# A change to a kernel

A Trainium2 kernel in Tile. Each change is traced through the code before it is run; then its result is given, and at the end why.

## The inputs

From the reference program:

~~~python
kernel_name = 'mk_xattn_seq_d4_seqx_r4_0c6d8c'
~~~

The reference program's inputs, by name, type and shape:

~~~text
x: float32 [2, 1024, 256]
ctx_1024: float32 [2, 77, 256]
mask_1xS2_bf0: bool [1, 77]
L0_xattn_norm1_scale: float32 [256]
L0_xattn_norm2_scale: float32 [256]
L0_xattn_Wq: float32 [256, 256]
L0_xattn_bq: float32 [256]
L0_xattn_Wk: float32 [256, 256]
L0_xattn_bk: float32 [256]
L0_xattn_Wv: float32 [256, 256]
L0_xattn_bv: float32 [256]
L0_xattn_Wz: float32 [256, 256]
L0_xattn_bz: float32 [256]
L0_xattn_Wgz: float32 [256, 256]
L0_xattn_bgz: float32 [256]
L0_xattn_Wgh: float32 [256, 256]
L0_xattn_bgh: float32 [256]
L0_xattn_Wg1: float32 [256, 64]
L0_xattn_bg1: float32 [64]
L0_xattn_Wg2: float32 [64, 256]
L0_xattn_bg2: float32 [256]
L0_xattn_Wgc1: float32 [256, 64]
L0_xattn_bgc1: float32 [64]
L0_xattn_Wgc2: float32 [64, 256]
L0_xattn_bgc2: float32 [256]
L0_xattn_Awq: float32 [256, 256]
L0_xattn_abq: float32 [256]
L0_xattn_Awk: float32 [256, 256]
L0_xattn_abk: float32 [256]
L0_xattn_Awv: float32 [256, 256]
L0_xattn_abv: float32 [256]
L0_xattn_Awo: float32 [256, 256]
L0_xattn_abo: float32 [256]
L0_xattn_Wf1: float32 [256, 1024]
L0_xattn_bf1: float32 [1024]
L0_xattn_Wf2: float32 [1024, 256]
L0_xattn_bf2: float32 [256]
L1_xattn_norm1_w: float32 [256]
L1_xattn_norm1_b: float32 [256]
L1_xattn_norm2_w: float32 [256]
L1_xattn_norm2_b: float32 [256]
L1_xattn_norm3_w: float32 [256]
L1_xattn_norm3_b: float32 [256]
L1_xattn_gamma1: float32 [256]
L1_xattn_gamma2: float32 [256]
L1_xattn_fc1_w: float32 [4, 256]
L1_xattn_fc1_b: float32 [4]
L1_xattn_fc2_w: float32 [256, 4]
L1_xattn_fc2_b: float32 [256]
L2_xattn_Wq: float32 [256, 256]
L2_xattn_bq: float32 [256]
L2_xattn_Wk: float32 [256, 256]
L2_xattn_bk: float32 [256]
L2_xattn_Wv: float32 [256, 256]
L2_xattn_bv: float32 [256]
L2_xattn_Wo: float32 [256, 256]
L2_xattn_ln_gamma: float32 [256]
L2_xattn_ln_beta: float32 [256]
L3_xattn_m_norm_w: float32 [256]
L3_xattn_in_proj_w: float32 [256, 1288]
L3_xattn_conv_w: float32 [768, 4]
L3_xattn_conv_b: float32 [768]
L3_xattn_dt_bias: float32 [8]
L3_xattn_A_log: float32 [8]
L3_xattn_D_skip: float32 [8]
L3_xattn_gnorm_w: float32 [512]
L3_xattn_out_proj_w: float32 [512, 256]
L3_xattn_ca_ln_w: float32 [256]
L3_xattn_ca_ln_b: float32 [256]
L3_xattn_Wq: float32 [256, 256]
L3_xattn_Wk: float32 [256, 256]
L3_xattn_Wv: float32 [256, 256]
L3_xattn_Wo: float32 [256, 256]
~~~

## The kernel

This version passes the check below. Parts that the changes do not touch are left out, as marked.

~~~python
import math
from contextlib import ExitStack
import concourse.bass as bass
import concourse.tile as tile
from concourse import mybir
from concourse._compat import with_exitstack
from concourse.masks import make_identity
F32 = mybir.dt.float32
U8 = mybir.dt.uint8
AF = mybir.ActivationFunctionType
ALU = mybir.AluOpType
AX = mybir.AxisListType
PSUM = bass.MemoryType.PSUM
P = 128
B = 2
T = 1024
D = 256
M = 77
NB = T // P
NG = B * NB
FF = 1024
DI = 512
NS = 128
HM = 8
GELU_C = math.sqrt(2.0 / math.pi)
VECS = [
# ... lines 27 to 30 left out
ROWS = [
# ... lines 32 to 34 left out
]
def _offsets(items):
    at, n = {}, 0
    for name, size in items:
        at[name] = (n, size)
        n += size
    return at, n
VOFF, NV = _offsets(VECS)
ROFF = [_offsets(r) for r in ROWS]
def bc(ap, axis, n):
    ap = ap.unsqueeze(axis)
    shape = list(ap.shape)
    shape[axis] = n
    return ap.to_broadcast(shape)
@with_exitstack
def tile_xattn_stack(ctx: ExitStack, tc: tile.TileContext, io):
    nc = tc.nc
    const = ctx.enter_context(tc.tile_pool(name="const", bufs=1))
    small = ctx.enter_context(tc.tile_pool(name="small", bufs=4))
    ident = const.tile([P, P], F32, name="ident")
    make_identity(nc, ident)
    onesrow = const.tile([1, B * P], F32, name="onesrow")
    nc.gpsimd.memset(onesrow, 1.0)
    neghalf = const.tile([P, NG], F32, name="neghalf")
    nc.gpsimd.memset(neghalf, -0.5)
    def head_mask(hd, name):
        n = P // hd
        m = const.tile([P, n], F32, name=name)
        nc.gpsimd.memset(m, 1.0)
        nc.gpsimd.affine_select(
            out=m, in_=m, pattern=[[-hd, n]], compare_op=ALU.is_ge, fill=0.0, base=0, channel_multiplier=1
        )
        nc.gpsimd.affine_select(
            out=m, in_=m, pattern=[[hd, n]], compare_op=ALU.is_ge, fill=0.0, base=hd - 1, channel_multiplier=-1
        )
        return m
    hmask = {32: head_mask(32, "hmask32"), 16: head_mask(16, "hmask16")}
    vec = const.tile([P, NV], F32, name="vec")
    nc.sync.dma_start(out=vec, in_=io["vecs"])
    def col(name, i=0):
        return vec[:, VOFF[name][0] + i : VOFF[name][0] + i + 1]
    rows = {}
    def load_rows(pool, i):
        at, n = ROFF[i]
        r = pool.tile([P, n], F32, name=f"rows{i}")
        nc.gpsimd.dma_start(out=r, in_=io[f"rows{i}"].to_broadcast([P, n]))
        for name, (o, size) in at.items():
            rows[name] = r[:, o : o + size]
    def row(name, p=P):
        return rows[name][:p]
    def weight(pool, name, k, n, eng=None):
        w = pool.tile([P, k, n], F32, name="w_" + name)
        (eng or nc.sync).dma_start(out=w, in_=io[name].rearrange("(k p) n -> p k n", p=P))
        return w
    X = const.tile([P, NG, D], F32, name="X")
    ctxT = const.tile([P, 2, B * M], F32, name="ctxT")
    hpre = const.tile([P, NG, 4], F32, name="hpre")
    def rsqrt(src, scale, eps, p, n, tag):
        v = small.tile([p, n], F32, name="rv_" + tag)
        nc.vector.tensor_scalar(v, src, scale, eps, ALU.mult, ALU.add)
        r = small.tile([p, n], F32, name="rr_" + tag)
        nc.gpsimd.tensor_tensor(r, v, neghalf[:p, :n], ALU.pow)
        return r
    def rms(x, n, width, eps, tag, scratch):
        ss = small.tile([P, n], F32, name="ss_" + tag)
        for i in range(n):
            nc.scalar.activation(scratch[:, i], x[:, i], AF.Square, accum_out=ss[:, i : i + 1])
        return rsqrt(ss, 1.0 / width, eps, P, n, tag)
    def layernorm(out, x, n, w, b, p, tag, tmp_pool):
        mv = small.tile([p, n, 2], F32, name="mv_" + tag)
        for i in range(n):
            st = small.tile([p, 6], F32, name="st_" + tag)
            nc.vector.bn_stats(st, x[:, i])
            nc.vector.bn_aggr(mv[:, i], st)
        rstd = rsqrt(mv[:, :, 1], 1.0, 1e-5, p, n, tag)
        nmr = small.tile([p, n], F32, name="nm_" + tag)
        nc.vector.scalar_tensor_tensor(nmr, mv[:, :, 0], -1.0, rstd, ALU.mult, ALU.mult)
        y = tmp_pool.tile([p, n, D], F32, name="lny_" + tag)
        for i in range(n):
            nc.vector.tensor_scalar(
                y[:, i], x[:, i], rstd[:, i : i + 1], nmr[:, i : i + 1], ALU.mult, ALU.add
            )
        nc.gpsimd.tensor_tensor(y, y, bc(w, 1, n), ALU.mult)
        nc.gpsimd.tensor_tensor(out, y, bc(b, 1, n), ALU.add)
    def keys_values(pool, ps, Wk, kb, Wv, vb, hd, tag):
        ng = D // hd // 4
        kT = pool.tile([P, 2, B, M], F32, name="kT_" + tag)
        kp = ps.tile([P, 2, B * M], F32, name="ps")
        for c in range(2):
            for k in range(2):
                nc.tensor.matmul(
                    kp[:, c], Wk[:, k, c * P : (c + 1) * P], ctxT[:, k], start=(k == 0), stop=(k == 1)
                )
        for c in range(2):
            flat = kT[:, c].rearrange("p b m -> p (b m)")
            if kb is None:
                nc.scalar.copy(flat, kp[:, c])
            else:
                nc.scalar.activation(flat, kp[:, c], AF.Identity, bias=col(kb, c))
        kbd = pool.tile([P, ng, B, 4, M], F32, name="kbd_" + tag)
        per_chunk = P // hd
        for g in range(ng):
            c, lo = divmod(4 * g, per_chunk)
            for b in range(B):
                nc.gpsimd.tensor_tensor(
                    kbd[:, g, b], bc(kT[:, c, b], 1, 4), bc(hmask[hd][:, lo : lo + 4], 2, M), ALU.mult
                )
        vp = ps.tile([P, B, D], F32, name="ps")
        for b in range(B):
            for k in range(2):
                nc.tensor.matmul(
                    vp[:M, b], ctxT[:, k, b * M : (b + 1) * M], Wv[:, k], start=(k == 0), stop=(k == 1)
                )
        vh = pool.tile([M, B, D], F32, name="vh_" + tag)
        if vb is None:
            nc.vector.tensor_copy(vh, vp[:M])
        else:
            nc.vector.tensor_tensor(vh, vp[:M], bc(row(vb, M), 1, B), ALU.add)
        return kbd, vh
    def attention(pool, ps, wide, lhsT, kv, b, hd, scale, mask=None):
        kbd, vh = kv
        nh = D // hd
        o_ps = ps.tile([P, nh, hd], F32, name="ps")
        rs = small.tile([P, nh], F32, name="att_rs")
        for gp in range(nh // 8):
            sc = wide.tile([P, 2, 512], F32, name="wide")
            for g in range(2):
                grp = 2 * gp + g
                nc.tensor.matmul(
                    sc[:, g, : 4 * M],
                    lhsT(4 * grp * hd // P),
                    kbd[:, grp, b].rearrange("p h m -> p (h m)"),
                    start=True,
                    stop=True,
                )
            s4 = sc[:, :, : 4 * M].rearrange("p g (h m) -> p g h m", m=M)
            es = pool.tile([P, 2, 4, M], F32, name="att_es")
            if mask is not None:
                keep, drop = mask
                es8 = es.rearrange("p g h m -> p (g h) m")
                for g in range(2):
                    nc.vector.tensor_tensor(es[:, g], s4[:, g], bc(keep, 1, 4), ALU.mult)
                nc.gpsimd.tensor_tensor(es8, es8, bc(drop, 1, 8), ALU.add)
                s4 = es
            mx = small.tile([P, 2, 4], F32, name="att_mx")
            nc.vector.tensor_reduce(mx, s4, AX.X, ALU.max)
            nc.vector.tensor_tensor(es, s4, bc(mx, 3, M), ALU.subtract)
            ef = es.rearrange("p g h m -> p (g h m)")
            nc.scalar.activation(ef, ef, AF.Exp, scale=(scale if mask is None else 1.0))
            sm = small.tile([P, 8], F32, name="att_sm")
            nc.vector.tensor_reduce(sm, es.rearrange("p g h m -> p (g h) m"), AX.X, ALU.add)
            nc.vector.reciprocal(rs[:, 8 * gp : 8 * gp + 8], sm)
            for g in range(2):
                pT = ps.tile([P, 4, P], F32, name="ps")
                for h in range(4):
                    nc.tensor.transpose(pT[:M, h], es[:, g, h], ident)
                pS = pool.tile([M, 4, P], F32, name="att_pS")
                nc.scalar.copy(pS, pT[:M])
                for h in range(4):
                    head = 8 * gp + 4 * g + h
                    nc.tensor.matmul(
                        o_ps[:, head],
                        pS[:, h],
                        vh[:, b, head * hd : (head + 1) * hd],
                        start=True,
                        stop=True,
                    )
        o = pool.tile([P, nh, hd], F32, name="att_o")
        nc.vector.tensor_tensor(o, o_ps, bc(rs, 2, hd), ALU.mult)
        of = o.rearrange("p h e -> p (h e)")
        oT_ps = ps.tile([P, 2, P], F32, name="ps")
        for k in range(2):
            nc.tensor.transpose(oT_ps[:, k], of[:, k * P : (k + 1) * P], ident)
        oT = pool.tile([P, 2, P], F32, name="att_oT")
        nc.scalar.copy(oT, oT_ps)
        return oT
    with ExitStack() as pa:
        w0 = pa.enter_context(tc.tile_pool(name="w0", bufs=1))
        wk2 = pa.enter_context(tc.tile_pool(name="wk2", bufs=2))
        wk1 = pa.enter_context(tc.tile_pool(name="wk1", bufs=1))
        step = pa.enter_context(tc.tile_pool(name="step", bufs=3))
        ps = pa.enter_context(tc.tile_pool(name="ps0", bufs=4, space=PSUM))
        wide = pa.enter_context(tc.tile_pool(name="wide0", bufs=1, space=PSUM))
        psz = pa.enter_context(tc.tile_pool(name="psz", bufs=2, space=PSUM))
        xb0 = wk2.tile([P, B, D], F32, name="xb", bufs=3)
        nc.sync.dma_start(out=xb0, in_=io["x"][:, 0:P, :].rearrange("b t d -> t b d"))
        ctx_t = w0.tile([M, B, D], F32, name="ctx_t")
# ... lines 222 to 224 left out
        Wk = weight(w0, "Wk", 2, D)
        Wg1 = w0.tile([P, 2, P], F32, name="Wg1")
        nc.gpsimd.memset(Wg1, 0.0)
        nc.sync.dma_start(out=Wg1[:, :, 0:64], in_=io["Wg1"].rearrange("(k p) n -> p k n", p=P))
        Wgc1 = w0.tile([P, 2, P], F32, name="Wgc1")
        nc.gpsimd.memset(Wgc1, 0.0)
        nc.sync.dma_start(out=Wgc1[:, :, 64:128], in_=io["Wgc1"].rearrange("(k p) n -> p k n", p=P))
        Wg2 = w0.tile([P, D], F32, name="Wg2")
        nc.gpsimd.memset(Wg2, 0.0)
        nc.sync.dma_start(out=Wg2[0:64], in_=io["Wg2"])
        Wgc2 = w0.tile([P, D], F32, name="Wgc2")
# ... lines 236 to 239 left out
        bgrow = w0.tile([1, 2 * D], F32, name="bgrow")
# ... lines 241 to 243 left out
        Awk = weight(w0, "Awk", 2, D)
        Awv = weight(w0, "Awv", 2, D)
        Awo = weight(w0, "Awo", 2, D)
        Wv = weight(w0, "Wv", 2, D)
        Wf1 = weight(w0, "Wf1", 2, FF)
        Wf2 = weight(w0, "Wf2", 8, D)
        fc1 = w0.tile([P, 2, 4], F32, name="fc1")
        nc.sync.dma_start(out=fc1, in_=io["fc1T"].rearrange("(k p) n -> p k n", p=P))
        hb = w0.tile([P, 6], F32, name="hb")
# ... lines 253 to 257 left out
        xbias = w0.tile([P, D], F32, name="xbias")
        nc.vector.scalar_tensor_tensor(xbias, row("bv"), 0.1, row("abo"), ALU.mult, ALU.add)
        gsum = w0.tile([1, D], F32, name="gsum")
        nc.vector.tensor_tensor(gsum, bgrow[:, 0:D], bgrow[:, D : 2 * D], ALU.add)
        def pre(j, xb):
            xn = wk1.tile([P, B, D], F32, name="xn")
# ... lines 264 to 266 left out
            tp = ps.tile([P, 2, B, P], F32, name="ps")
# ... lines 268 to 270 left out
            xnT = wk2.tile([P, 2, P, B], F32, name="xnT", bufs=3)
# ... lines 272 to 275 left out
            def project(W, src):
                pp = ps.tile([P, 2, P, B], F32, name="ps")
                for c in range(2):
                    for k in range(2):
                        nc.tensor.matmul(
                            pp[:, c], W[:, k, c * P : (c + 1) * P], src[:, k], start=(k == 0), stop=(k == 1)
                        )
                return pp
            zp = project(Wz, xnT)
            z = wk1.tile([P, 2, P, B], F32, name="z")
            hz = wk2.tile([P, P, 2, B], F32, name="hz")
# ... lines 287 to 291 left out
            kt = wk1.tile([P, 2, P, B], F32, name="kt")
            for c in range(2):
                nc.scalar.activation(kt[:, c], kp[:, c], AF.Identity, bias=col("bk", c))
            zg = psz.tile([P, P, 2, B], F32, name="zg")
# ... lines 296 to 306 left out
            gp = ps.tile([P, P * B], F32, name="ps")
# ... lines 308 to 310 left out
            u = wk1.tile([P, P * B], F32, name="gu")
            nc.scalar.activation(u, gp, AF.Identity, bias=col("bg"))
            gl = gelu2(u, P * B, "g")
            g1 = wk2.tile([P, P, 2, B], F32, name="g1")
            th = []
            for i, W in enumerate((Wg2, Wgc2)):
                sp = ps.tile([P, 2, P, B], F32, name="ps")
                tt = wk1.tile([P, P, 2, B], F32, name=f"th{i}")
# ... lines 319 to 331 left out
            q = wk1.tile([P, 2, P, B], F32, name="q")
# ... lines 333 to 335 left out
            qh = wk2.tile([P, 2, P, B], F32, name="qh", bufs=3)
# ... lines 337 to 339 left out
        def gelu2(u, n, tag):
            w = wk2.tile([P, n], F32, name="gw_" + tag)
            nc.scalar.activation(w, u, AF.Square)
            nc.vector.tensor_scalar(w, w, 0.044715, 1.0, ALU.mult, ALU.add)
            nc.gpsimd.tensor_tensor(w, w, u, ALU.mult)
            nc.scalar.activation(w, w, AF.Tanh, scale=GELU_C)
            nc.vector.scalar_tensor_tensor(w, w, 1.0, u, ALU.add, ALU.mult)
            return w
        def scan(h, h_prev, hz, g1, zg):
            for t in range(P):
# ... lines 350 to 355 left out
                d = step.tile([P, 2, B], F32, name="sd")
                r = step.tile([P, 2, B], F32, name="sr")
                th = step.tile([P, 2, B], F32, name="sth")
                m = step.tile([P, 2, B], F32, name="sm")
# ... lines 360 to 366 left out
        cp = ps.tile([P, 2, B, M], F32, name="ps")
# ... lines 368 to 372 left out
        kv0 = keys_values(w0, ps, Awk, "abk", Awv, "abv", 32, "0")
        nxT = w0.tile([P, 2, B, M], F32, name="nxT")
        nf = w0.tile([M, B, 4], F32, name="nf")
        with tc.tile_pool(name="kw", bufs=1) as kw:
            nx = kw.tile([M, B, D], F32, name="nx")
            layernorm(nx, ctx_t, B, row("n1w", M), row("n1b", M), M, "c", kw)
            nxT_ps = ps.tile([P, 2, B, M], F32, name="ps")
            for k in range(2):
# ... lines 381 to 383 left out
            nf_ps = ps.tile([P, B, 4], F32, name="ps")
# ... lines 385 to 388 left out
        def post(j, xb, xnT, h, qh):
            xp = wk1.tile([P, B, D], F32, name="xp")
            nc.gpsimd.tensor_tensor(xp, xb, bc(xbias, 1, B), ALU.add)
            xr = wk2.tile([P, B, D], F32, name="xr")
            for b in range(B):
                oT = attention(
                    wk2, ps, wide, lambda c, b=b: qh[:, c, :, b], kv0, b, 32, 1.0 / math.sqrt(32.0)
                )
                cps = ps.tile([P, D], F32, name="ps")
# ... lines 398 to 407 left out
            xn = wk1.tile([P, B, D], F32, name="xn2")
# ... lines 409 to 411 left out
            tp = ps.tile([P, 2, B, P], F32, name="ps")
# ... lines 413 to 415 left out
            xT = wk1.tile([P, 2, B, P], F32, name="x2T")
            for k in range(2):
                nc.scalar.activation(xT[:, k], tp[:, k], AF.Copy, scale=col("n2", k))
            gT = wk1.tile([P, 4, 2, B, P], F32, name="gT")
            for f2 in range(4):
                fp = ps.tile([P, 2, B * P], F32, name="ps")
# ... lines 422 to 428 left out
                u = wk2.tile([P, 2, B * P], F32, name="fu")
# ... lines 430 to 433 left out
                w = wk2.tile([P, 2 * B * P], F32, name="fw")
# ... lines 435 to 440 left out
            for b in range(B):
                op = ps.tile([P, D], F32, name="ps")
# ... lines 443 to 447 left out
            tq = ps.tile([P, 2, B, P], F32, name="ps")
# ... lines 449 to 451 left out
            nT = wk1.tile([P, 2, B, P], F32, name="nT")
            nc.scalar.copy(nT, tq)
            sc = ps.tile([P, B, M], F32, name="ps")
# ... lines 455 to 457 left out
            mx = small.tile([P, B], F32, name="c_mx")
            nc.vector.tensor_reduce(mx, sc, AX.X, ALU.max)
            es = wk1.tile([P, B, M], F32, name="c_es")
            nc.vector.tensor_tensor(es, sc, bc(mx, 2, M), ALU.subtract)
            nc.scalar.activation(es, es, AF.Exp, scale=1.0 / 16.0)
            sm = small.tile([P, B], F32, name="c_sm")
            nc.vector.tensor_reduce(sm, es, AX.X, ALU.add)
            rs = small.tile([P, B], F32, name="c_rs")
            nc.vector.reciprocal(rs, sm)
            pT = ps.tile([P, B, P], F32, name="ps")
            for b in range(B):
                nc.tensor.transpose(pT[:M, b], es[:, b], ident)
            pS = wk1.tile([M, B, P], F32, name="c_pS")
            nc.scalar.copy(pS, pT[:M])
            hp = ps.tile([P, B, 4], F32, name="ps")
# ... lines 473 to 478 left out
        h_prev = w0.tile([P, 2, B], F32, name="h0")
# ... lines 480 to 482 left out
        for j in range(NB):
            xb, xnT, hz, g1, zg, qh = cur
            h = wk2.tile([P, P, 2, B], F32, name="h")
            with tc.high_priority():
                h_prev = scan(h, h_prev, hz, g1, zg)
            if j + 1 < NB:
                xn_ = wk2.tile([P, B, D], F32, name="xb", bufs=3)
# ... lines 490 to 497 left out
    w3 = ctx.enter_context(tc.tile_pool(name="w3", bufs=1))
# ... lines 499 to 501 left out
    Wq3 = weight(w3, "L3Wq", 2, D, nc.gpsimd)
    Wo3 = weight(w3, "L3Wo", 2, D, nc.gpsimd)
    Wk3 = weight(w3, "L3Wk", 2, D, nc.gpsimd)
    Wv3 = weight(w3, "L3Wv", 2, D, nc.gpsimd)
    for k in range(4):
        nc.gpsimd.tensor_scalar(Wout[:, k], Wout[:, k], col("gn", k), None, ALU.mult)
    with ExitStack() as pb:
        w1 = pb.enter_context(tc.tile_pool(name="w1", bufs=1))
        wk2 = pb.enter_context(tc.tile_pool(name="wkb", bufs=2))
        ps = pb.enter_context(tc.tile_pool(name="psb", bufs=4, space=PSUM))
        wide = pb.enter_context(tc.tile_pool(name="wideb", bufs=2, space=PSUM))
        kv3 = keys_values(w3, ps, Wk3, None, Wv3, None, 32, "3")
        load_rows(w1, 1)
        fc2 = w1.tile([5, D], F32, name="fc2")
        nc.sync.dma_start(out=fc2, in_=io["fc2a"])
        Wq2 = weight(w1, "L2Wq", 2, D)
        Wo2 = weight(w1, "L2Wo", 2, D)
        kv2 = keys_values(
            w1, ps, weight(w1, "L2Wk", 2, D), "k2b", weight(w1, "L2Wv", 2, D), "v2b", 16, "2"
        )
        hg = w1.tile([P, NG, 5], F32, name="hg")
        nc.vector.memset(hg, 1.0)
        nc.scalar.activation(hg[:, :, 0:4], hpre, AF.Gelu)
        hT = w1.tile([5, NG, P], F32, name="hT")
        for q4 in range(NG // 4):
            tp = ps.tile([P, 4, P], F32, name="ps")
            for i in range(4):
                nc.tensor.transpose(tp[:5, i], hg[:, 4 * q4 + i], ident)
            nc.vector.tensor_copy(hT[:, 4 * q4 : 4 * q4 + 4], tp[:5])
        cross = w1.tile([P, NG, D], F32, name="cross")
        ncr = w1.tile([P, NG, D], F32, name="ncr")
        ncT = w1.tile([P, 2, NG, P], F32, name="ncT")
        for g in range(0, NG, 2):
            cp = ps.tile([P, 2, D], F32, name="ps")
            for i in range(2):
                nc.tensor.matmul(cp[:, i], hT[:, g + i], fc2, start=True, stop=True)
            nc.scalar.copy(cross[:, g : g + 2], cp)
            layernorm(ncr[:, g : g + 2], cross[:, g : g + 2], 2, row("n3w"), row("n3b"), P, "n", wk2)
            tp = ps.tile([P, 2, 2, P], F32, name="ps")
# ... lines 541 to 544 left out
        def self_attention(g):
            b = g // NB
            sc = wide.tile([P, 2, 512], F32, name="wide")
            for half in range(2):
                for k in range(2):
                    lo = b * NB + half * 4
                    nc.tensor.matmul(
                        sc[:, half], ncT[:, k, g], ncT[:, k, lo : lo + 4].rearrange("p g t -> p (g t)"),
                        start=(k == 0), stop=(k == 1),
                    )
            scf = sc.rearrange("p a n -> p (a n)")
            mx = small.tile([P, 1], F32, name="s_mx")
            nc.vector.tensor_reduce(mx, scf, AX.X, ALU.max)
            nm = small.tile([P, 1], F32, name="s_nm")
            nc.vector.tensor_scalar(nm, mx, -1.0 / 16.0, None, ALU.mult)
            es = wk2.tile([P, NB, P], F32, name="s_es")
            sm = small.tile([P, 1], F32, name="s_sm")
            nc.scalar.activation(
                es.rearrange("p g t -> p (g t)"), scf, AF.Exp, scale=1.0 / 16.0, bias=nm, accum_out=sm
            )
            rs = small.tile([P, 1], F32, name="s_rs")
            nc.vector.reciprocal(rs, sm)
            pS = wk2.tile([P, NB, P], F32, name="s_pS")
            for half in range(2):
                pT = ps.tile([P, 4, P], F32, name="ps")
                for i in range(4):
                    nc.tensor.transpose(pT[:, i], es[:, 4 * half + i], ident)
                if half == 0:
                    nc.scalar.copy(pS[:, 0:4], pT)
                else:
                    nc.vector.tensor_copy(pS[:, 4:8], pT)
            op = ps.tile([P, D], F32, name="ps")
            for kt in range(NB):
                nc.tensor.matmul(op, pS[:, kt], ncr[:, b * NB + kt], start=(kt == 0), stop=(kt == NB - 1))
            a = wk2.tile([P, D], F32, name="s_a")
            nc.vector.scalar_tensor_tensor(a, op, rs, row("ga1"), ALU.mult, ALU.mult)
            nc.gpsimd.tensor_tensor(a, a, cross[:, g], ALU.add)
            nc.gpsimd.tensor_tensor(a, a, row("ga2"), ALU.mult)
            nc.gpsimd.tensor_tensor(X[:, g], X[:, g], a, ALU.add)
        def channels(src, k_scale, g0, dst):
            for k in range(2):
                tp = ps.tile([P, 4, P], F32, name="ps")
                for i in range(4):
                    nc.tensor.transpose(tp[:, i], src(g0 + i)[:, k * P : (k + 1) * P], ident)
                if k_scale is not None:
                    nc.scalar.activation(dst[:, k], tp, AF.Copy, scale=col(k_scale, k))
                elif k == 0:
                    nc.scalar.copy(dst[:, k], tp)
                else:
                    nc.vector.tensor_copy(dst[:, k], tp)
        def layer2(g0):
            xT = wk2.tile([P, 2, 4, P], F32, name="l2xT")
            channels(lambda g: X[:, g], None, g0, xT)
            qT = wk2.tile([P, 2, 4, P], F32, name="l2qT")
            for c in range(2):
                qp = ps.tile([P, 4 * P], F32, name="ps")
                for k in range(2):
                    nc.tensor.matmul(
                        qp, Wq2[:, k, c * P : (c + 1) * P], xT[:, k].rearrange("p g t -> p (g t)"),
                        start=(k == 0), stop=(k == 1),
                    )
                nc.scalar.activation(
                    qT[:, c].rearrange("p g t -> p (g t)"), qp, AF.Identity, bias=col("q2b", c)
                )
            for i in range(4):
                g = g0 + i
                oT = attention(wk2, ps, wide, lambda c, i=i: qT[:, c, i], kv2, g // NB, 16, 0.25)
                op = ps.tile([P, D], F32, name="ps")
                for k in range(2):
                    nc.tensor.matmul(op, oT[:, k], Wo2[:, k], start=(k == 0), stop=(k == 1))
                xa = wk2.tile([P, 1, D], F32, name="l2x")
                nc.vector.tensor_tensor(xa[:, 0], op, X[:, g], ALU.add)
                layernorm(X[:, g : g + 1], xa, 1, row("ln2g"), row("ln2b"), P, "l2", wk2)
        for g in range(NG):
            self_attention(g)
            if g % 4 == 3:
                layer2(g - 3)
    with ExitStack() as pc:
        big = pc.enter_context(tc.tile_pool(name="big", bufs=1))
        tri = big.tile([P, P], F32, name="tri")
# ... lines 625 to 628 left out
        low = big.tile([P, P], F32, name="low")
# ... lines 630 to 633 left out
        ones = big.tile([P, P], F32, name="ones")
        nc.gpsimd.memset(ones, 1.0)
        mu8 = big.tile([P, M], U8, name="mu8")
        nc.sync.dma_start(out=mu8, in_=io["mask"].to_broadcast([P, M]))
        drop = big.tile([P, M], F32, name="drop")
        keep = big.tile([P, M], F32, name="keep")
        att_scale = 1.0 / math.sqrt(32.0)
# ... lines 641 to 643 left out
        conv = big.tile([P, 6, B, T], F32, name="conv")
        sz = big.tile([P, NG, DI], F32, name="sz")
        dt = big.tile([P, NG, HM], F32, name="dt")
        adt = big.tile([P, NG, HM], F32, name="adt")
        ecum = big.tile([P, NG, HM], F32, name="ecum")
        etot = big.tile([P, NG, HM], F32, name="etot")
        eend = big.tile([P, NG, HM], F32, name="eend")
        flat = lambda t: t.rearrange("p g h -> p (g h)")
        with ExitStack() as pd:
            wkc = pd.enter_context(tc.tile_pool(name="wkc", bufs=2))
            ps = pd.enter_context(tc.tile_pool(name="psc", bufs=7, space=PSUM))
            ps1 = pd.enter_context(tc.tile_pool(name="psd", bufs=1, space=PSUM))
            dtp = ps1.tile([P, NG, HM], F32, name="dtp")
            for b in range(B):
                xT = wkc.tile([P, 2, NB, P], F32, name="mxT", bufs=1)
                for h4 in range(2):
                    g0 = b * NB + 4 * h4
                    xn = wkc.tile([P, 4, D], F32, name="mxn")
# ... lines 662 to 664 left out
                    for k in range(2):
                        tp = ps.tile([P, 4, P], F32, name="ps")
# ... lines 667 to 669 left out
                for ct in range(6):
                    xpad = wkc.tile([P, 3 + T], F32, name="xpad")
                    nc.gpsimd.memset(xpad[:, 0:3], 0.0)
                    for h4 in range(2):
                        cp = ps.tile([P, 4 * P], F32, name="ps")
# ... lines 675 to 690 left out
                for i in range(NB):
                    g = b * NB + i
                    zp = ps.tile([P, DI], F32, name="ps")
# ... lines 694 to 700 left out
            v = wkc.tile([P, NG, HM], F32, name="sp_v", bufs=1)
            nc.vector.tensor_tensor(v, dtp, bc(row("dtb"), 1, NG), ALU.add)
            e = wkc.tile([P, NG, HM], F32, name="sp_e", bufs=1)
            nc.vector.scalar_tensor_tensor(e, v, -1.0, v, ALU.mult, ALU.max)
            nc.scalar.activation(flat(e), flat(e), AF.Exp, scale=-1.0)
            u1 = wkc.tile([P, NG, HM], F32, name="sp_u", bufs=1)
            nc.vector.tensor_scalar(u1, e, 1.0, None, ALU.add)
            lg = wkc.tile([P, NG, HM], F32, name="sp_l", bufs=1)
            nc.scalar.activation(flat(lg), flat(u1), AF.Ln)
            w = wkc.tile([P, NG, HM], F32, name="sp_w", bufs=1)
# ... lines 711 to 716 left out
            nA = small.tile([P, HM], F32, name="nA")
            nc.scalar.activation(nA, row("alog"), AF.Exp)
            nc.vector.scalar_tensor_tensor(adt, dt, -1.0, bc(nA, 1, NG), ALU.mult, ALU.mult)
            for lhsT, dst in ((tri, ecum), (ones, etot), (low, eend)):
                sp = ps.tile([P, NG * HM], F32, name="ps")
                nc.tensor.matmul(sp, lhsT, flat(adt), start=True, stop=True)
                nc.scalar.activation(flat(dst), sp, AF.Exp)
        wk = pc.enter_context(tc.tile_pool(name="wkd", bufs=2))
        ps = pc.enter_context(tc.tile_pool(name="pse", bufs=4, space=PSUM))
        wide = pc.enter_context(tc.tile_pool(name="widee", bufs=2, space=PSUM))
        heads = lambda t: t.rearrange("p (h e) -> p h e", h=HM)
        state = [big.tile([NS, DI], F32, name=f"state{b}") for b in range(B)]
        for b in range(B):
            nc.gpsimd.memset(state[b], 0.0)
        def mamba(b, i):
            g = b * NB + i
            S = state[b]
            tok = slice(i * P, (i + 1) * P)
            BT = conv[:, 4, b, tok]
            CT = conv[:, 5, b, tok]
            xp = ps.tile([P, DI], F32, name="ps")
            for c in range(4):
                nc.tensor.transpose(xp[:, c * P : (c + 1) * P], conv[:, c, b, tok], ident)
            u = wk.tile([P, DI], F32, name="m_u")
            nc.vector.tensor_tensor(heads(u), heads(xp), bc(dt[:, g], 2, 64), ALU.mult)
            y = wk.tile([P, DI], F32, name="m_y")
            nc.vector.tensor_tensor(heads(y), heads(xp), bc(row("dsk"), 2, 64), ALU.mult)
            bp = ps.tile([P, 2, P], F32, name="ps")
            nc.tensor.transpose(bp[:, 0], BT, ident)
            nc.tensor.matmul(bp[:, 1], BT, CT, start=True, stop=True)
            Bt = wk.tile([P, NS], F32, name="m_B")
            nc.scalar.copy(Bt, bp[:, 0])
            GT = wk.tile([P, P], F32, name="m_G")
            nc.vector.tensor_tensor(GT, bp[:, 1], tri, ALU.mult)
            mv = wk.tile([P, HM, P], F32, name="m_mv", bufs=1)
            nc.gpsimd.tensor_tensor(mv, bc(tri, 1, HM), bc(adt[:, g], 2, P), ALU.mult)
            L = wk.tile([P, HM, P], F32, name="m_L")
            lp = wide.tile([P, 2, 512], F32, name="wide")
# ... lines 755 to 762 left out
            ip = ps.tile([P, DI], F32, name="ps")
            nc.tensor.matmul(ip, CT, S, start=True, stop=True)
            t1 = wk.tile([P, DI], F32, name="m_t1")
            nc.vector.tensor_tensor(heads(t1), heads(ip), bc(ecum[:, g], 2, 64), ALU.mult)
            nc.gpsimd.tensor_tensor(y, y, t1, ALU.add)
            yp = ps.tile([P, DI], F32, name="ps")
# ... lines 769 to 773 left out
            uw = wk.tile([P, DI], F32, name="m_uw")
            nc.gpsimd.tensor_tensor(heads(uw), heads(u), bc(eend[:, g], 2, 64), ALU.mult)
            sp = ps.tile([P, DI], F32, name="ps")
# ... lines 777 to 779 left out
            nc.gpsimd.tensor_tensor(y, y, sz[:, g], ALU.mult)
            rstd = rms(y.unsqueeze(1), 1, DI, 1e-5, "y", uw.unsqueeze(1))
            nc.vector.tensor_scalar(y, y, rstd, None, ALU.mult)
            tp = ps.tile([P, 4, P], F32, name="ps")
            for c in range(4):
                nc.tensor.transpose(tp[:, c], y[:, c * P : (c + 1) * P], ident)
            yT = wk.tile([P, 4, P], F32, name="m_yT")
            nc.scalar.copy(yT, tp)
            op = ps.tile([P, D], F32, name="ps")
# ... lines 789 to 791 left out
        def cross_attention(b, i):
            g = b * NB + i
            xl = wk.tile([P, 1, D], F32, name="c_xl")
            layernorm(xl, X[:, g : g + 1], 1, row("lng"), row("lnb"), P, "x3", wk)
            tp = ps.tile([P, 2, P], F32, name="ps")
            for k in range(2):
                nc.tensor.transpose(tp[:, k], xl[:, 0, k * P : (k + 1) * P], ident)
            xT = wk.tile([P, 2, P], F32, name="c_xT")
            nc.scalar.copy(xT, tp)
            qp = ps.tile([P, 2, P], F32, name="ps")
            for c in range(2):
                for k in range(2):
                    nc.tensor.matmul(
                        qp[:, c], Wq3[:, k, c * P : (c + 1) * P], xT[:, k], start=(k == 0), stop=(k == 1)
                    )
            qT = wk.tile([P, 2, P], F32, name="c_qT")
            nc.scalar.copy(qT, qp)
            oT = attention(wk, ps, wide, lambda c: qT[:, c], kv3, b, 32, att_scale, (keep, drop))
            op = ps.tile([P, D], F32, name="ps")
            for k in range(2):
                nc.tensor.matmul(op, oT[:, k], Wo3[:, k], start=(k == 0), stop=(k == 1))
            xo = wk.tile([P, D], F32, name="c_xo")
            nc.vector.tensor_tensor(xo, op, X[:, g], ALU.add)
            nc.sync.dma_start(out=io["out"][b, i * P : (i + 1) * P, :], in_=xo)
        for i in range(NB):
            for b in range(B):
                mamba(b, i)
                cross_attention(b, i)
def _pack(inp):
    import numpy as np
    a = {k: np.asarray(v) for k, v in inp.items()}
    def cols(v):
        return v.reshape(-1, P).T
    l0, l1, l2, l3 = ("L%d_xattn_" % i for i in range(4))
    vecs = {
        "n1": cols(a[l0 + "norm1_scale"]), "bq": cols(a[l0 + "bq"]), "bk": cols(a[l0 + "bk"]),
        "bz": cols(a[l0 + "bz"]), "bg": cols(np.concatenate([a[l0 + "bg1"], a[l0 + "bgc1"]])),
        "bg2": cols(a[l0 + "bg2"]), "bgc2": cols(a[l0 + "bgc2"]), "abq": cols(a[l0 + "abq"]),
        "abk": cols(a[l0 + "abk"]), "n2": cols(a[l0 + "norm2_scale"]), "bf1": cols(a[l0 + "bf1"]),
        "q2b": cols(a[l2 + "bq"]), "k2b": cols(a[l2 + "bk"]), "mn": cols(a[l3 + "m_norm_w"]),
        "cb": cols(a[l3 + "conv_b"]),
        "cw": a[l3 + "conv_w"].reshape(6, P, 4).transpose(1, 0, 2).reshape(P, 24),
        "gn": cols(a[l3 + "gnorm_w"]),
    }
    rows = {
        "abo": a[l0 + "abo"], "bv": a[l0 + "bv"], "abv": a[l0 + "abv"], "bf2": a[l0 + "bf2"],
        "v2b": a[l2 + "bv"],
        "n1w": a[l1 + "norm1_w"], "n1b": a[l1 + "norm1_b"], "n2w": a[l1 + "norm2_w"],
        "n2b": a[l1 + "norm2_b"], "n3w": a[l1 + "norm3_w"], "n3b": a[l1 + "norm3_b"],
        "ga1": a[l1 + "gamma1"], "ga2": a[l1 + "gamma2"],
        "ln2g": a[l2 + "ln_gamma"], "ln2b": a[l2 + "ln_beta"],
        "lng": a[l3 + "ca_ln_w"], "lnb": a[l3 + "ca_ln_b"],
        "dtb": a[l3 + "dt_bias"], "alog": a[l3 + "A_log"], "dsk": a[l3 + "D_skip"],
        "f1b": a[l1 + "fc1_b"],
    }
    out = {
        "x": a["x"], "ctx": a["ctx_1024"], "mask": a["mask_1xS2_bf0"].view(np.uint8),
        "vecs": np.concatenate([vecs[n] for n, _ in VECS], axis=1),
        **{f"rows{i}": np.concatenate([rows[n] for n, _ in r])[None, :] for i, r in enumerate(ROWS)},
        "bgates": np.concatenate([a[l0 + "bgz"], a[l0 + "bgh"]])[None, :],
        "fc1T": a[l1 + "fc1_w"].T, "fc2a": np.concatenate([a[l1 + "fc2_w"].T, a[l1 + "fc2_b"][None, :]]),
        "in_proj": a[l3 + "in_proj_w"], "out_proj": a[l3 + "out_proj_w"],
    }
    for n in ("Wq", "Wk", "Wv", "Wz", "Wgz", "Wgh", "Wg1", "Wg2", "Wgc1", "Wgc2",
              "Awq", "Awk", "Awv", "Awo", "Wf1", "Wf2"):
        out[n] = a[l0 + n]
    for n in ("Wq", "Wk", "Wv", "Wo"):
        out["L2" + n] = a[l2 + n]
        out["L3" + n] = a[l3 + n]
    return {k: np.ascontiguousarray(v) for k, v in out.items()}
def kernel(**inputs):
# ... lines 863 to 866 left out
    for name, a in _pack(inputs).items():
        arrays[f"in_{name}"] = a
        io[name] = nc.dram_tensor(f"in_{name}", a.shape, mybir.dt.from_np(a.dtype), kind="ExternalInput").ap()
    io["out"] = nc.dram_tensor("out_dram", (B, T, D), F32, kind="ExternalOutput").ap()
# ... lines 871 to 875 left out
~~~

## The check

Each version is built for the chip and then run in the instruction-level simulator with its race detector on. The run must end, and the outputs must be finite and agree with the reference within bounds. A version can fail by a data race, a semaphore race, a deadlock, NaN or inf, wrong values, a read of memory that it has not written, or a refusal by the build. The simulator fills memory that was never written with NaN and refuses most reads of bytes that still belong to an earlier tile. Tile gives a tile its slot at its first write; tiles of one tag take their slots in the order in which the code first writes them, while other ready work may be reordered; a deadlock over slots is found when the kernel is built. The race detector takes semaphore waits and drains, with what follows from them, as order. Queue order serves between TensorE's matmuls and transposes, except in the row-tile case below; on another engine it does not order a compute instruction's write after an earlier compute instruction's read, whatever the distance. It also counts as data races, when nothing orders them, two engines on one PSUM bank and 32-partition quadrant, reads included; two matmuls from different row tiles of one tiling mode into one bank and quadrant; and two Pool instructions in which different Q7 cores both read or both write the same 16 partitions, the cores being counted from each operand's start partition. A wait on an engine's compute instruction covers its earlier compute instructions. Most reads of SBUF or PSUM bytes last written under another tensor's name are refused, padding included.

## Change 1, to the kernel above

~~~diff
--- before.py
+++ after.py
@@ -46,6 +46,21 @@
     shape = list(ap.shape)
     shape[axis] = n
     return ap.to_broadcast(shape)
+def interleave(jobs, width):
+    waiting, active, ended = list(jobs), [], set()
+    while waiting or active:
+        for job in list(waiting):
+            if len(active) >= width:
+                break
+            if all(x in ended for x in job[2]):
+                waiting.remove(job)
+                active.append(job)
+        for job in list(active):
+            try:
+                next(job[1])
+            except StopIteration:
+                active.remove(job)
+                ended.add(job[0])
 @with_exitstack
 def tile_xattn_stack(ctx: ExitStack, tc: tile.TileContext, io):
     nc = tc.nc
@@ -116,9 +131,9 @@
             )
         nc.gpsimd.tensor_tensor(y, y, bc(w, 1, n), ALU.mult)
         nc.gpsimd.tensor_tensor(out, y, bc(b, 1, n), ALU.add)
-    def keys_values(pool, ps, Wk, kb, Wv, vb, hd, tag):
+    def keys_values(pool, scratch, ps, Wk, kb, Wv, vb, hd, tag):
         ng = D // hd // 4
-        kT = pool.tile([P, 2, B, M], F32, name="kT_" + tag)
+        kT = scratch.tile([P, 2, B, M], F32, name="kT_" + tag)
         kp = ps.tile([P, 2, B * M], F32, name="ps")
         for c in range(2):
             for k in range(2):
@@ -151,11 +166,10 @@
         else:
             nc.vector.tensor_tensor(vh, vp[:M], bc(row(vb, M), 1, B), ALU.add)
         return kbd, vh
-    def attention(pool, ps, wide, lhsT, kv, b, hd, scale, mask=None):
+    def attention(pool, ps, wide, lhsT, kv, b, hd, scale, mask=None, bufs=2):
         kbd, vh = kv
         nh = D // hd
-        o_ps = ps.tile([P, nh, hd], F32, name="ps")
-        rs = small.tile([P, nh], F32, name="att_rs")
+        o = pool.tile([P, nh, hd], F32, name="att_o", bufs=bufs)
         for gp in range(nh // 8):
             sc = wide.tile([P, 2, 512], F32, name="wide")
             for g in range(2):
@@ -168,7 +182,7 @@
                     stop=True,
                 )
             s4 = sc[:, :, : 4 * M].rearrange("p g (h m) -> p g h m", m=M)
-            es = pool.tile([P, 2, 4, M], F32, name="att_es")
+            es = pool.tile([P, 2, 4, M], F32, name="att_es", bufs=bufs)
             if mask is not None:
                 keep, drop = mask
                 es8 = es.rearrange("p g h m -> p (g h) m")
@@ -179,34 +193,40 @@
             mx = small.tile([P, 2, 4], F32, name="att_mx")
             nc.vector.tensor_reduce(mx, s4, AX.X, ALU.max)
             nc.vector.tensor_tensor(es, s4, bc(mx, 3, M), ALU.subtract)
+            yield
             ef = es.rearrange("p g h m -> p (g h m)")
             nc.scalar.activation(ef, ef, AF.Exp, scale=(scale if mask is None else 1.0))
             sm = small.tile([P, 8], F32, name="att_sm")
             nc.vector.tensor_reduce(sm, es.rearrange("p g h m -> p (g h) m"), AX.X, ALU.add)
-            nc.vector.reciprocal(rs[:, 8 * gp : 8 * gp + 8], sm)
+            rs = small.tile([P, 8], F32, name="att_rs")
+            nc.vector.reciprocal(rs, sm)
+            yield
+            pS = pool.tile([M, 2, 4, P], F32, name="att_pS", bufs=bufs)
             for g in range(2):
                 pT = ps.tile([P, 4, P], F32, name="ps")
                 for h in range(4):
                     nc.tensor.transpose(pT[:M, h], es[:, g, h], ident)
-                pS = pool.tile([M, 4, P], F32, name="att_pS")
-                nc.scalar.copy(pS, pT[:M])
-                for h in range(4):
-                    head = 8 * gp + 4 * g + h
-                    nc.tensor.matmul(
-                        o_ps[:, head],
-                        pS[:, h],
-                        vh[:, b, head * hd : (head + 1) * hd],
-                        start=True,
-                        stop=True,
-                    )
-        o = pool.tile([P, nh, hd], F32, name="att_o")
-        nc.vector.tensor_tensor(o, o_ps, bc(rs, 2, hd), ALU.mult)
+                nc.scalar.copy(pS[:, g], pT[:M])
+            yield
+            o_ps = ps.tile([P, 8, hd], F32, name="ps")
+            for h in range(8):
+                head = 8 * gp + h
+                nc.tensor.matmul(
+                    o_ps[:, h],
+                    pS[:, h // 4, h % 4],
+                    vh[:, b, head * hd : (head + 1) * hd],
+                    start=True,
+                    stop=True,
+                )
+            nc.vector.tensor_tensor(o[:, 8 * gp : 8 * gp + 8], o_ps, bc(rs, 2, hd), ALU.mult)
+            yield
         of = o.rearrange("p h e -> p (h e)")
         oT_ps = ps.tile([P, 2, P], F32, name="ps")
         for k in range(2):
             nc.tensor.transpose(oT_ps[:, k], of[:, k * P : (k + 1) * P], ident)
-        oT = pool.tile([P, 2, P], F32, name="att_oT")
+        oT = pool.tile([P, 2, P], F32, name="att_oT", bufs=bufs)
         nc.scalar.copy(oT, oT_ps)
+        yield
         return oT
     with ExitStack() as pa:
         w0 = pa.enter_context(tc.tile_pool(name="w0", bufs=1))
@@ -370,10 +390,10 @@
                 nc.tensor.transpose(cp[:, k, b], ctx_t[:, b, k * P : (k + 1) * P], ident[:M, :M])
         nc.vector.tensor_copy(ctxT, cp.rearrange("p k b m -> p k (b m)"))
         state0 = pre(0, xb0)
-        kv0 = keys_values(w0, ps, Awk, "abk", Awv, "abv", 32, "0")
         nxT = w0.tile([P, 2, B, M], F32, name="nxT")
         nf = w0.tile([M, B, 4], F32, name="nf")
         with tc.tile_pool(name="kw", bufs=1) as kw:
+            kv0 = keys_values(w0, kw, ps, Awk, "abk", Awv, "abv", 32, "0")
             nx = kw.tile([M, B, D], F32, name="nx")
             layernorm(nx, ctx_t, B, row("n1w", M), row("n1b", M), M, "c", kw)
             nxT_ps = ps.tile([P, 2, B, M], F32, name="ps")
@@ -390,9 +410,9 @@
             xp = wk1.tile([P, B, D], F32, name="xp")
             nc.gpsimd.tensor_tensor(xp, xb, bc(xbias, 1, B), ALU.add)
             xr = wk2.tile([P, B, D], F32, name="xr")
-            for b in range(B):
-                oT = attention(
-                    wk2, ps, wide, lambda c, b=b: qh[:, c, :, b], kv0, b, 32, 1.0 / math.sqrt(32.0)
+            def mix(b):
+                oT = yield from attention(
+                    wk2, ps, wide, lambda c: qh[:, c, :, b], kv0, b, 32, 1.0 / math.sqrt(32.0)
                 )
                 cps = ps.tile([P, D], F32, name="ps")
                 for k in range(2):
@@ -405,6 +425,7 @@
                         start=False, stop=(k == 1), skip_group_check=True,
                     )
                 nc.vector.tensor_tensor(xr[:, b], cps, xp[:, b], ALU.add)
+            interleave([(b, mix(b), ()) for b in range(B)], B)
             xn = wk1.tile([P, B, D], F32, name="xn2")
             rstd = rms(xr, B, D, 1e-6, "r", xn)
             for b in range(B):
@@ -501,40 +522,40 @@
     Wout = weight(w3, "out_proj", 4, D, nc.gpsimd)
     Wq3 = weight(w3, "L3Wq", 2, D, nc.gpsimd)
     Wo3 = weight(w3, "L3Wo", 2, D, nc.gpsimd)
-    Wk3 = weight(w3, "L3Wk", 2, D, nc.gpsimd)
-    Wv3 = weight(w3, "L3Wv", 2, D, nc.gpsimd)
     for k in range(4):
         nc.gpsimd.tensor_scalar(Wout[:, k], Wout[:, k], col("gn", k), None, ALU.mult)
     with ExitStack() as pb:
         w1 = pb.enter_context(tc.tile_pool(name="w1", bufs=1))
-        wk2 = pb.enter_context(tc.tile_pool(name="wkb", bufs=2))
         ps = pb.enter_context(tc.tile_pool(name="psb", bufs=4, space=PSUM))
         wide = pb.enter_context(tc.tile_pool(name="wideb", bufs=2, space=PSUM))
-        kv3 = keys_values(w3, ps, Wk3, None, Wv3, None, 32, "3")
         load_rows(w1, 1)
         fc2 = w1.tile([5, D], F32, name="fc2")
         nc.sync.dma_start(out=fc2, in_=io["fc2a"])
         Wq2 = weight(w1, "L2Wq", 2, D)
         Wo2 = weight(w1, "L2Wo", 2, D)
-        kv2 = keys_values(
-            w1, ps, weight(w1, "L2Wk", 2, D), "k2b", weight(w1, "L2Wv", 2, D), "v2b", 16, "2"
-        )
+        with tc.tile_pool(name="kwb", bufs=1) as kw:
+            kv2 = keys_values(
+                w1, kw, ps, weight(kw, "L2Wk", 2, D), "k2b", weight(kw, "L2Wv", 2, D), "v2b", 16, "2"
+            )
+            kv3 = keys_values(
+                w3, kw, ps, weight(kw, "L3Wk", 2, D), None, weight(kw, "L3Wv", 2, D), None, 32, "3"
+            )
+        wk2 = pb.enter_context(tc.tile_pool(name="wkb", bufs=2))
         hg = w1.tile([P, NG, 5], F32, name="hg")
         nc.vector.memset(hg, 1.0)
         nc.scalar.activation(hg[:, :, 0:4], hpre, AF.Gelu)
-        hT = w1.tile([5, NG, P], F32, name="hT")
-        for q4 in range(NG // 4):
-            tp = ps.tile([P, 4, P], F32, name="ps")
-            for i in range(4):
-                nc.tensor.transpose(tp[:5, i], hg[:, 4 * q4 + i], ident)
-            nc.vector.tensor_copy(hT[:, 4 * q4 : 4 * q4 + 4], tp[:5])
         cross = w1.tile([P, NG, D], F32, name="cross")
         ncr = w1.tile([P, NG, D], F32, name="ncr")
         ncT = w1.tile([P, 2, NG, P], F32, name="ncT")
         for g in range(0, NG, 2):
+            ht = ps.tile([P, 2, P], F32, name="ps")
+            for i in range(2):
+                nc.tensor.transpose(ht[:5, i], hg[:, g + i], ident)
+            hT = wk2.tile([5, 2, P], F32, name="hT")
+            nc.vector.tensor_copy(hT, ht[:5])
             cp = ps.tile([P, 2, D], F32, name="ps")
             for i in range(2):
-                nc.tensor.matmul(cp[:, i], hT[:, g + i], fc2, start=True, stop=True)
+                nc.tensor.matmul(cp[:, i], hT[:, i], fc2, start=True, stop=True)
             nc.scalar.copy(cross[:, g : g + 2], cp)
             layernorm(ncr[:, g : g + 2], cross[:, g : g + 2], 2, row("n3w"), row("n3b"), P, "n", wk2)
             tp = ps.tile([P, 2, 2, P], F32, name="ps")
@@ -557,14 +578,15 @@
             nc.vector.tensor_reduce(mx, scf, AX.X, ALU.max)
             nm = small.tile([P, 1], F32, name="s_nm")
             nc.vector.tensor_scalar(nm, mx, -1.0 / 16.0, None, ALU.mult)
-            es = wk2.tile([P, NB, P], F32, name="s_es")
+            es = wk2.tile([P, NB, P], F32, name="s_es", bufs=3)
             sm = small.tile([P, 1], F32, name="s_sm")
             nc.scalar.activation(
                 es.rearrange("p g t -> p (g t)"), scf, AF.Exp, scale=1.0 / 16.0, bias=nm, accum_out=sm
             )
             rs = small.tile([P, 1], F32, name="s_rs")
             nc.vector.reciprocal(rs, sm)
-            pS = wk2.tile([P, NB, P], F32, name="s_pS")
+            yield
+            pS = wk2.tile([P, NB, P], F32, name="s_pS", bufs=3)
             for half in range(2):
                 pT = ps.tile([P, 4, P], F32, name="ps")
                 for i in range(4):
@@ -573,9 +595,11 @@
                     nc.scalar.copy(pS[:, 0:4], pT)
                 else:
                     nc.vector.tensor_copy(pS[:, 4:8], pT)
+                yield
             op = ps.tile([P, D], F32, name="ps")
             for kt in range(NB):
                 nc.tensor.matmul(op, pS[:, kt], ncr[:, b * NB + kt], start=(kt == 0), stop=(kt == NB - 1))
+            yield
             a = wk2.tile([P, D], F32, name="s_a")
             nc.vector.scalar_tensor_tensor(a, op, rs, row("ga1"), ALU.mult, ALU.mult)
             nc.gpsimd.tensor_tensor(a, a, cross[:, g], ALU.add)
@@ -592,9 +616,11 @@
                     nc.scalar.copy(dst[:, k], tp)
                 else:
                     nc.vector.tensor_copy(dst[:, k], tp)
-        def layer2(g0):
+        queries = {}
+        def layer2_queries(g0):
             xT = wk2.tile([P, 2, 4, P], F32, name="l2xT")
             channels(lambda g: X[:, g], None, g0, xT)
+            yield
             qT = wk2.tile([P, 2, 4, P], F32, name="l2qT")
             for c in range(2):
                 qp = ps.tile([P, 4 * P], F32, name="ps")
@@ -606,19 +632,25 @@
                 nc.scalar.activation(
                     qT[:, c].rearrange("p g t -> p (g t)"), qp, AF.Identity, bias=col("q2b", c)
                 )
-            for i in range(4):
-                g = g0 + i
-                oT = attention(wk2, ps, wide, lambda c, i=i: qT[:, c, i], kv2, g // NB, 16, 0.25)
-                op = ps.tile([P, D], F32, name="ps")
-                for k in range(2):
-                    nc.tensor.matmul(op, oT[:, k], Wo2[:, k], start=(k == 0), stop=(k == 1))
-                xa = wk2.tile([P, 1, D], F32, name="l2x")
-                nc.vector.tensor_tensor(xa[:, 0], op, X[:, g], ALU.add)
-                layernorm(X[:, g : g + 1], xa, 1, row("ln2g"), row("ln2b"), P, "l2", wk2)
-        for g in range(NG):
-            self_attention(g)
-            if g % 4 == 3:
-                layer2(g - 3)
+            queries[g0] = qT
+        def layer2(g):
+            i = g % 4
+            qT = queries[g - i]
+            oT = yield from attention(wk2, ps, wide, lambda c: qT[:, c, i], kv2, g // NB, 16, 0.25, bufs=3)
+            op = ps.tile([P, D], F32, name="ps")
+            for k in range(2):
+                nc.tensor.matmul(op, oT[:, k], Wo2[:, k], start=(k == 0), stop=(k == 1))
+            xa = wk2.tile([P, 1, D], F32, name="l2x")
+            nc.vector.tensor_tensor(xa[:, 0], op, X[:, g], ALU.add)
+            yield
+            layernorm(X[:, g : g + 1], xa, 1, row("ln2g"), row("ln2b"), P, "l2", wk2)
+        jobs = []
+        for g0 in range(0, NG, 4):
+            four = range(g0, g0 + 4)
+            jobs += [(("self", g), self_attention(g), ()) for g in four]
+            jobs.append((("q", g0), layer2_queries(g0), [("self", g) for g in four]))
+            jobs += [(("l2", g), layer2(g), [("q", g0)]) for g in four]
+        interleave(jobs, 3)
     with ExitStack() as pc:
         big = pc.enter_context(tc.tile_pool(name="big", bufs=1))
         tri = big.tile([P, P], F32, name="tri")
@@ -748,6 +780,7 @@
             nc.scalar.copy(Bt, bp[:, 0])
             GT = wk.tile([P, P], F32, name="m_G")
             nc.vector.tensor_tensor(GT, bp[:, 1], tri, ALU.mult)
+            yield
             mv = wk.tile([P, HM, P], F32, name="m_mv", bufs=1)
             nc.gpsimd.tensor_tensor(mv, bc(tri, 1, HM), bc(adt[:, g], 2, P), ALU.mult)
             L = wk.tile([P, HM, P], F32, name="m_L")
@@ -760,31 +793,37 @@
                 L.rearrange("p h t -> p (h t)"), lp.rearrange("p a n -> p (a n)"), AF.Exp
             )
             nc.gpsimd.tensor_tensor(L, L, bc(GT, 1, HM), ALU.mult)
+            yield
             ip = ps.tile([P, DI], F32, name="ps")
             nc.tensor.matmul(ip, CT, S, start=True, stop=True)
             t1 = wk.tile([P, DI], F32, name="m_t1")
             nc.vector.tensor_tensor(heads(t1), heads(ip), bc(ecum[:, g], 2, 64), ALU.mult)
             nc.gpsimd.tensor_tensor(y, y, t1, ALU.add)
+            yield
             yp = ps.tile([P, DI], F32, name="ps")
             for h in range(HM):
                 nc.tensor.matmul(
                     yp[:, h * 64 : (h + 1) * 64], L[:, h], u[:, h * 64 : (h + 1) * 64], start=True, stop=True
                 )
             nc.vector.tensor_tensor(y, yp, y, ALU.add)
+            yield
             uw = wk.tile([P, DI], F32, name="m_uw")
             nc.gpsimd.tensor_tensor(heads(uw), heads(u), bc(eend[:, g], 2, 64), ALU.mult)
             sp = ps.tile([P, DI], F32, name="ps")
             nc.tensor.matmul(sp, Bt, uw, start=True, stop=True)
             nc.gpsimd.tensor_tensor(heads(S), heads(S), bc(etot[:, g], 2, 64), ALU.mult)
             nc.vector.tensor_tensor(S, sp, S, ALU.add)
+            yield
             nc.gpsimd.tensor_tensor(y, y, sz[:, g], ALU.mult)
             rstd = rms(y.unsqueeze(1), 1, DI, 1e-5, "y", uw.unsqueeze(1))
             nc.vector.tensor_scalar(y, y, rstd, None, ALU.mult)
+            yield
             tp = ps.tile([P, 4, P], F32, name="ps")
             for c in range(4):
                 nc.tensor.transpose(tp[:, c], y[:, c * P : (c + 1) * P], ident)
             yT = wk.tile([P, 4, P], F32, name="m_yT")
             nc.scalar.copy(yT, tp)
+            yield
             op = ps.tile([P, D], F32, name="ps")
             for c in range(4):
                 nc.tensor.matmul(op, yT[:, c], Wout[:, c], start=(c == 0), stop=(c == 3))
@@ -793,11 +832,13 @@
             g = b * NB + i
             xl = wk.tile([P, 1, D], F32, name="c_xl")
             layernorm(xl, X[:, g : g + 1], 1, row("lng"), row("lnb"), P, "x3", wk)
+            yield
             tp = ps.tile([P, 2, P], F32, name="ps")
             for k in range(2):
                 nc.tensor.transpose(tp[:, k], xl[:, 0, k * P : (k + 1) * P], ident)
             xT = wk.tile([P, 2, P], F32, name="c_xT")
             nc.scalar.copy(xT, tp)
+            yield
             qp = ps.tile([P, 2, P], F32, name="ps")
             for c in range(2):
                 for k in range(2):
@@ -806,17 +847,22 @@
                     )
             qT = wk.tile([P, 2, P], F32, name="c_qT")
             nc.scalar.copy(qT, qp)
-            oT = attention(wk, ps, wide, lambda c: qT[:, c], kv3, b, 32, att_scale, (keep, drop))
+            yield
+            oT = yield from attention(wk, ps, wide, lambda c: qT[:, c], kv3, b, 32, att_scale, (keep, drop))
             op = ps.tile([P, D], F32, name="ps")
             for k in range(2):
                 nc.tensor.matmul(op, oT[:, k], Wo3[:, k], start=(k == 0), stop=(k == 1))
             xo = wk.tile([P, D], F32, name="c_xo")
             nc.vector.tensor_tensor(xo, op, X[:, g], ALU.add)
             nc.sync.dma_start(out=io["out"][b, i * P : (i + 1) * P, :], in_=xo)
+        jobs = []
         for i in range(NB):
-            for b in range(B):
-                mamba(b, i)
-                cross_attention(b, i)
+            jobs += [(("m", b, i), mamba(b, i), [("m", b, i - 1)] if i else []) for b in range(B)]
+            jobs += [
+                (("a", b, i), cross_attention(b, i), [("m", b, i)] + ([("a", b, i - 1)] if i else []))
+                for b in range(B)
+            ]
+        interleave(jobs, 4)
 def _pack(inp):
     import numpy as np
     a = {k: np.asarray(v) for k, v in inp.items()}
~~~

### Trace

1. Hunks in order.
 - `interleave` is new: a build-time round-robin over generators, with a width and named dependencies.
 - `keys_values` puts `kT_*` in a `scratch` pool.
 - `attention` becomes a generator. `rs` is [P, 8] per `gp`, `att_pS` is [M, 2, 4, P], `o_ps` is [P, 8, hd] per `gp`, and `bufs` is a parameter.
 - `kv0` moves inside pool `kw`. `post` gets `mix(b)`.
 - The L2/L3 key and value weights move to pool `kwb`, closed before `wkb` opens.
 - `hT` becomes [5, 2, P] per pair of groups.
 - `self_attention`, `layer2_queries` and `layer2` become jobs of width 3; `mamba` and `cross_attention` become jobs of width 4.

2. `interleave`: can it spin or skip a dependency? A job is admitted only if `all(x in ended for x in job[2])`, and a name enters `ended` at StopIteration. Names match: `("self", g)`, `("q", g0)`, `("m", b, i - 1)`, `("a", b, i - 1)`. At i = 0 the m list is empty. Each chain is acyclic, so Python ends. Jobs of `mix` have `()` and ids 0 and 1.

3. Late binding: `mix(b)`, `self_attention(g)`, `layer2(g)` and `mamba(b, i)` take values as arguments, and their lambdas capture generator locals. `qT = queries[g - i]` runs only at the first `next`, after job q ended and stored `queries[g0] = qT`. Closed.

4. `attention` arithmetic. For hd = 32, nh = 8: one `gp`. For hd = 16, nh = 16: `gp` 0 and 1. At `gp` = 1, h = 5: head = 13, weights `pS[:, 1, 1]`, values `vh[:, b, 208:224]`, output `o_ps[:, 5]`; the old head was 8 + 4 + 1 = 13. `o[:, 8:16]` times `bc(rs, 2, hd)` is [P, 8, hd] on both sides. Every column of `o` is written before `of` is transposed. Each matmul is its own group with start and stop, so clearing bits in the bank loses no pending sum. VectorE takes one PSUM input, `o_ps`. Values hold.

5. Unwritten bytes: `pT` is written on 77 partitions and read as `pT[:M]`; `pS[:, g]` is filled for g = 0 and 1 before its eight matmuls. `sc` is read only on `: 4 * M`. For `hT`, `ht[:5, i]` is written for i = 0, 1, copied to [5, 2, P], and used as `hT[:, i]` for group g + i with `fc2` [5, D]. At g = 14 it takes `hg[:, 14]` and `hg[:, 15]`. No unwritten byte is read.

6. Do moved weights have writers in time? `weight(kw, ...)` issues the DMA at the call, into a tile of that name. `load_rows(w1, 1)` still precedes the use of `v2b`. `kbd` and `vh` live in `w1`/`w3`, so nothing from `kwb` is read after it closes. `kv0` uses `kw` for `kT_0` only; its results are in `w0`. Closed.

7. Slots in pb, width 3. A self job takes five calls, q two, l2 eleven. Rounds 1-5: self 0-2; rounds 6-10: self 3-5; round 11: q0, self 6, self 7; round 13: l2(0); round 16: l2(1), l2(2); round 24: l2(3); round 27: q4 and self 8.
 - `s_es` and `s_pS` have 3 slots for at most 3 jobs.
 - `s_rs` spans four yields, with 4 slots in `small`.
 - `att_es`, `att_pS`, `att_o`, `att_oT` have 3 slots, at most one live each per job.

8. `op` of `self_attention` crosses a yield: could three of them starve `ps`? In round 4 three are open of four slots. Their readers in round 5 need `s_a` and `rs`, and no further `ps` tile, so they can always release. `pT`, `qp`, `o_ps`, `oT_ps` are opened and drained inside one segment. `wide` is read to the end (`es` subtract, or Exp) before the first yield. No cycle here.

9. `l2x` has 2 slots and crosses a yield: can three l2 jobs need three? l2(0) writes it in round 22 and drains in 23; l2(1) and l2(2) write in round 25 and drain in 26. Even with three at once, the draining layernorm needs only `lny_l2` and `small` tiles, none waiting on a later `l2x`, and ready work may move ahead. `l2qT`: q8 is admitted at about round 53, after l2(3) ended at 34, so two suffice.

10. Slots in pc, width 4: chaining allows at most two m jobs and two a jobs. m takes eight calls, a nine. After m(0,0), m(1,0) the four active jobs are a(0,0), a(1,0), m(0,1), m(1,1). All `m_*` tags have 2 slots for 2 jobs; `m_mv` with `bufs=1` is made in the segment containing its left-out consumer lines, and no printed use follows the yield. `c_xl`, `c_xT`, `c_qT` and `att_*` have 2 slots for 2 jobs. No `ps` tile printed in `mamba` or `cross_attention` survives a yield. The last jobs, a(0,7) and a(1,7), run alone.

11. Slots in pa: two `mix` jobs, `wide0` with one slot. Job 1's `sc` waits for job 0's subtract, which stands earlier in the code and depends on nothing of job 1. `att_*` have two slots. `cps` lies in the last segment; its middle lines are left out.

12. Data order across jobs: a(b, i) reads `X[:, g]` after m(b, i) ended, so its reads follow in the traced order and Tile records the dependency. `state[b]` is read in one segment and updated later by the same b chain. Self jobs write only their own `X[:, g]`, and `ncT`, `ncr`, `cross` are read-only by then. Semaphores are generated from these accesses, and no manual one is added. PSUM tiles are separate banks, and same-bank engine pairs within a tile are serialized.

13. Space, pb: growth is `s_es` 4096, `s_pS` 4096, `att_es` 2464, `att_o` 1024, `att_pS` 8192, `att_oT` 1024, `hT` 2048, total 22944. Removed: old `hT` 8192, L2 weights 4096, `kT_2` 1232, L3 weights plus `kT_3` 5328, total 18848. Net 4096 bytes. `wkb` is 77024; with `const` near 20000, `w1` near 73700, `w3` near 27600 including an assumed in_proj tile, and `small` near 6000, about 204000 against the about 208 KiB the Trainium skill's SBUF page leaves. Left-out sizes keep this from being exact. The pc phase changes by 4096 - 5328, a shrink. The pa phase gains 4096 on an estimated 190000.

14. PSUM banks: pa 4 + 2 + 2 = 8; pb 4 + 4 = 8; pc 4 + 4 = 8, unchanged, and every new PSUM tile fits one 2 KiB bank. Engines of new operands: ScalarE copies PSUM to SBUF, VectorE multiplies from PSUM, GpSimd gets no PSUM operand.

15. Weighing: no certain fault emerged. The riskiest access is the `op` tile of `self_attention` held over a yield with three jobs, closed by `nc.vector.scalar_tensor_tensor(a, op, rs, row("ga1"), ...)`, which needs no new `ps` slot; next is the pb space, with a few KiB estimated to spare. The forecast is that the version passes, with a slot or space refusal as the remaining doubt.

Verdict before the run: it passes the check (chance of passing: 85 in 100).

### Result

The version passed the check.

## Why change 1 passed

A near version deadlocked:

~~~text
DeadlockException: Deadlock detected!
Tile s_es_16644 (needed by I-16646, InstActivation from kernel.py::584) is waiting for a slot of tag 's_es' (without tag= or offset=, a tile's tag is its name) of pool 'wkb' (bufs=2); all of that tag's slots are held by s_es_16634, s_es_16639.
Tile wide_16775 (needed by I-16776, InstMatmult from kernel.py::572) is waiting for a slot of tag 'wide' (without tag= or offset=, a tile's tag is its name) of pool 'wideb' (bufs=2); all of that tag's slots are held by wide_16616, wide_16625.
If the tiles on a line above must be live at the same time, raise bufs= for their tag or give some of them another tag.
[cut]
~~~

From that version to this one (the hunks that bear on the fault; 10 others are left out):

~~~diff
--- before.py
+++ after.py
@@ -579,6 +579,5 @@
             nm = small.tile([P, 1], F32, name="s_nm")
             nc.vector.tensor_scalar(nm, mx, -1.0 / 16.0, None, ALU.mult)
-            yield
-            es = wk2.tile([P, NB, P], F32, name="s_es")
+            es = wk2.tile([P, NB, P], F32, name="s_es", bufs=3)
             sm = small.tile([P, 1], F32, name="s_sm")
             nc.scalar.activation(
@@ -588,5 +587,5 @@
             nc.vector.reciprocal(rs, sm)
             yield
-            pS = wk2.tile([P, NB, P], F32, name="s_pS")
+            pS = wk2.tile([P, NB, P], F32, name="s_pS", bufs=3)
             for half in range(2):
                 pT = ps.tile([P, 4, P], F32, name="ps")
@@ -652,5 +651,5 @@
             jobs.append((("q", g0), layer2_queries(g0), [("self", g) for g in four]))
             jobs += [(("l2", g), layer2(g), [("q", g0)]) for g in four]
-        interleave(jobs, 4)
+        interleave(jobs, 3)
     with ExitStack() as pc:
         big = pc.enter_context(tc.tile_pool(name="big", bufs=1))
~~~

The easiest place to break is `s_es` in `self_attention`: Exp writes it before one `yield`, and the two halves' transposes read it after that, with a second `yield` between them. With `interleave(jobs, 3)`, three jobs hold it together, and `bufs=3` gives each a slot. `s_pS` crosses yields too and has `bufs=3`.

The near version ran `interleave(jobs, 4)` with two `s_es` slots and a `yield` between the last reads of `mx` and the Exp. Its message has `s_es_16644` waiting while `s_es_16634` and `s_es_16639` hold both slots.

The likely cycle, since the message is cut: the third job's Exp needs a slot that the first job frees only after its second-half transposes. Those write a `ps` tile that the code places after the third job's first-half `pT`, and that `pT` needs the third job's Exp. First writes of one tag keep code order, so nothing moves. The two `wide` tiles held are likely those of the third and fourth jobs, read by the max but not released, because their Exp, the last reader, cannot run; `wide_16775` waits behind them.

Here the Exp stands before the first `yield`, so `sc` is fully read within its own segment. The deciding rule, slots per tag with first writes in code order, comes from the check's text; the message confirms the waiting tags.

On a chip. No chip run of this version is shown, and a pass in the simulator leaves that open.

The trace in hindsight. Step 7 decided it: three `s_es` and `s_pS` slots for at most three jobs, with step 8 closing `wide` and `op`. Step 15 ranked `op` as riskiest, though the near run stalled on `s_es` and `wide`. Step 13 is false in "`wkb` is 77024": the printed tiles sum to 79072 bytes, 2048 more, the size of two slots of one [P, 1, D] tile such as `l2x` or `lny_l2`. Its growth of 22944 and net 4096 recount correctly. The phase totals in step 13, and step 10 on `m_mv` and step 11 on `cps`, rested on left-out lines or estimates. The pass settles the space and slot doubts for this build.

To carry over. When jobs are interleaved by yields, count for each tag the jobs that can hold a tile across a yield, and check that its slots reach that count where the work that releases the tile first writes a tile of another tag that stands, in first-write order, behind another job's tile that needs the waiting slot.
